# A change to a kernel

A Trainium2 kernel in raw Bass. Each change is traced through the code before it is run; then its result is given, and at the end why.

## The inputs

From the reference program:

~~~python
kernel_name = 'mk_flamingo_gated_d1_seqx_r4_5f485a'
~~~

The reference program's inputs, by name, type and shape:

~~~text
x: float32 [4, 512, 1024]
ctx_4096: float32 [4, 64, 1024]
g_xattn: float32 [1]
g_ffn: float32 [1]
L0_xattn_Wq: float32 [4096, 1024]
L0_xattn_Wk: float32 [1024, 1024]
L0_xattn_Wv: float32 [1024, 1024]
L0_xattn_Wd: float32 [1024, 4096]
L0_ffn_w_gate: float32 [512, 1024]
L0_ffn_s_wgate: float32 [512]
L0_ffn_w_up: float32 [512, 1024]
L0_ffn_s_wup: float32 [512]
L0_ffn_w_down: float32 [1024, 512]
L0_ffn_s_wdown: float32 [1024]
L0_ffn_inv_gate: float32 [1024]
L0_ffn_inv_up: float32 [1024]
L0_ffn_inv_inter: float32 [512]
~~~

## The kernel

This version passes the check below. Parts that the changes do not touch are left out, as marked.

~~~python
from contextlib import ExitStack
import numpy as np
import concourse.bass as bass
from concourse import mybir
F32 = mybir.dt.float32
F32R = mybir.dt.float32r
BF16 = mybir.dt.bfloat16
ACT = mybir.ActivationFunctionType
ALU = mybir.AluOpType
AX_X = mybir.AxisListType.X
P = 128
BATCH, SEQ, DIM = 4, 512, 1024
HEADS, KV_HEADS, HD, KEYS = 32, 8, 128, 64
FFN = 512
HALVES = 2
EC = DIM // P
FC = FFN // P
HTOK = BATCH * SEQ // HALVES
HTILES = HTOK // P
TILES = HALVES * HTILES
PTILES = SEQ // P
HKEYS = BATCH * KEYS // HALVES
PAIRS = HEADS // 2
UPP = HTILES // 2
GROUPS = KV_HEADS
UPG = 2 * UPP
UNITS = PAIRS * UPP
CH = 512
KVC = 256
KVB = 2 * DIM // KVC
SMALL = 3 * KVB + 12
GAP = 19328 - 17408 - 1024 - 18
SCALE = float(HD) ** -0.5
EPS = 1e-5
MAGIC = 12582912.0
QMAX = 127.0
LIMIT = 10.0
MASKED = -3.0e38
C_ID, C_COS, C_SIN, C_MASK, C_KCOS, C_KSIN = 0, 128, 128 + 4 * 128, 128 + 8 * 128, 192 + 8 * 128, 320 + 8 * 128
C_ATT = C_KCOS
C_ALL = C_KSIN + 128
def constants():
# ... lines 43 to 48 left out
    t[:, C_ID:C_ID + P] = np.eye(P, dtype=f)
    t[:, C_COS:C_SIN] = cos.reshape(PTILES, P, HD).transpose(1, 0, 2).reshape(P, -1)
    t[:, C_SIN:C_MASK] = sin.reshape(PTILES, P, HD).transpose(1, 0, 2).reshape(P, -1)
    t[:, C_MASK:C_KCOS] = np.where(np.arange(KEYS)[None, :] <= np.arange(P)[:, None], 0.0, MASKED)
    t[:, C_KCOS:C_KSIN] = np.tile(cos[:KEYS], (2, 1))
    t[:, C_KSIN:] = np.tile(sin[:KEYS], (2, 1))
    return t
def gated_block(nc, x, ctx_t, g_att, g_ffn, wq_t, wk_t, wv_t, wd_t, wg_t, wu_t, wo_t,
                s_gate, s_up, s_down, inv_gate, inv_up, inv_inter, consts, out):
    kv_dram = nc.dram_tensor("kv_scratch", (HALVES * GROUPS, P, 4, HKEYS), F32, kind="Internal").ap()
    x1_dram = nc.dram_tensor("x1_scratch", (TILES, P, DIM), F32, kind="Internal").ap()
    root = ExitStack()
    with root:
        def sem(name):
            return root.enter_context(nc.semaphore(name))
        def sb(stack, name, shape, dt):
            return stack.enter_context(nc.sbuf_tensor(name, [P] + shape, dt))
        cst = sb(root, "cst", [C_ATT], F32)
        eps = sb(root, "eps", [1], F32)
# ... lines 68 to 76 left out
        psum = root.enter_context(nc.psum_tensor("psum", [P, 8 * CH], F32))
        def bank(b, n=1):
            return psum[:, b * CH:(b + n) * CH]
        with ExitStack() as s:
            kcst = sb(s, "kcst", [C_ALL - C_ATT], F32)
            ctx = sb(s, "ctx", [EC, BATCH * KEYS], F32)
            ctx_hi = sb(s, "ctx_hi", [EC, BATCH * KEYS], F32R)
            ctx_lo = sb(s, "ctx_lo", [EC, BATCH * KEYS], F32R)
            kv_w = sb(s, "kv_w", [2, EC, KVC], F32)
            kv_hi = sb(s, "kv_hi", [2, EC, KVC], F32R)
            kv_lo = sb(s, "kv_lo", [2, EC, KVC], F32R)
            kv_a = sb(s, "kv_a", [KVC], F32)
            kv_b = sb(s, "kv_b", [KVC], F32)
            kv_all = sb(s, "kv_all", [2, GROUPS, 2, BATCH * KEYS], F32R)
        with ExitStack() as s:
            pt_hi = sb(s, "pt_hi", [2, 2, P], F32R)
            pt_lo = sb(s, "pt_lo", [2, 2, P], F32R)
            with ExitStack() as over:
                xp_a = sb(over, "xp_a", [2, DIM], F32)
            vw_hi = sb(s, "vw_hi", [2, 2, DIM], F32R)
            with ExitStack() as over:
                xp_b = sb(over, "xp_b", [2, DIM], F32)
            vw_lo = sb(s, "vw_lo", [2, 2, DIM], F32R)
            k_t = sb(s, "k_t", [2, HKEYS], F32R)
            v_t = sb(s, "v_t", [2, HKEYS + KEYS], F32R)
            q_hi = sb(s, "q_hi", [4, P], F32R)
            q_lo = sb(s, "q_lo", [4, P], F32R)
            prob = sb(s, "prob", [4, KEYS], F32)
            xt_hi = sb(s, "xt_hi", [EC, HTOK], F32R)
            xt_lo = sb(s, "xt_lo", [EC, HTOK], F32R)
            wq_hi = sb(s, "wq_hi", [2, EC * 256], F32R)
            wq_lo = sb(s, "wq_lo", [2, EC * 256], F32R)
            wd_hi = sb(s, "wd_hi", [4, CH], F32R)
            wd_lo = sb(s, "wd_lo", [4, CH], F32R)
            wq_st = sb(s, "wq_st", [2, CH], F32)
            wd_st = sb(s, "wd_st", [2, CH], F32)
            rot = sb(s, "rot", [2, CH], F32)
            red = sb(s, "red", [3, 4], F32)
# ... lines 115 to 143 left out
            v_su = sb(s, "v_su", [FFN], F32)
# ... lines 145 to 149 left out
        kv_ps, kv_dve, kv_tp, kv_out, kv_out_lo = sem("kv_ps"), sem("kv_dve"), sem("kv_tp"), sem("kv_out"), sem("kv_out_lo")
        kv_store = sem("kv_store")
        x_in = [sem(f"x_in{t}") for t in range(HTILES)]
        xs_in = [sem("xs_in0"), sem("xs_in1")]
        xl_in = [sem(f"xl_in{t}") for t in range(HTILES)]
        part_done, stat_done, root_done, small_done, xn_done = sem("part_done"), sem("stat_done"), sem("root_done"), sem("small_done"), sem("xn_done")
        xt_ps, xt_hi_done, xt_lo_done = sem("xt_ps"), sem("xt_hi_done"), sem("xt_lo_done")
        wq_in = [sem("wq_in0"), sem("wq_in1")]
        wd_in = [sem("wd_in0"), sem("wd_in1")]
        wq_hi_done, wq_lo_done = sem("wq_hi_done"), sem("wq_lo_done")
        wd_hi_done, wd_lo_done = sem("wd_hi_done"), sem("wd_lo_done")
        k_in, v_in = sem("k_in"), sem("v_in")
        q_done, rope_mul, rope_done, qt_ps, q_hi_done, q_lo_done = sem("q_done"), sem("rope_mul"), sem("rope_done"), sem("qt_ps"), sem("q_hi_done"), sem("q_lo_done")
        s_done, mask_done, max_done, sub_done, exp_done = sem("s_done"), sem("mask_done"), sem("max_done"), sem("sub_done"), sem("exp_done")
        sum_done, rcp_done, p_done = sem("sum_done"), sem("rcp_done"), sem("p_done")
        pt_ps, pt_hi_done, pt_lo_done = sem("pt_ps"), sem("pt_hi_done"), sem("pt_lo_done")
        vw_ps, vw_hi_done, vw_lo_done = sem("vw_ps"), sem("vw_hi_done"), sem("vw_lo_done")
        o_ps, o_done = sem("o_ps"), sem("o_done")
        x1_store = sem("x1_store")
        fw_in = [sem("fw_in0"), sem("fw_in1"), sem("fw_in2")]
        fv_in, fw_done = sem("fv_in"), sem("fw_done")
        xa_in = [sem("xa_in0"), sem("xa_in1")]
# ... lines 172 to 181 left out
        Q_BANK, T_BANK, S_BANK, O_BANK, V_BANK = 0, 2, 3, 4, 6
        scores = bank(S_BANK)[:, 0:2 * P]
# ... lines 184 to 188 left out
        def taken(tile):
            return stat_order.index(tile) + 1
        def rows_of(half, t):
            if half == 0 or t < 2 or t >= 6:
                return xn[:, t % 2, :]
            return (xp_a if t < 4 else xp_b)[:, t % 2, :]
        def w_view(t):
            return t[:, :, :].rearrange("p b (c n) -> p b c n", n=256)
        block = root.enter_context(nc.Block())
        @block.sync
        def _(sp):
            sp.dma_start(ctx[:, :, :], ctx_t).then_inc(ctx_in, 16)
            def stat_rows(t):
                if t >= 2:
                    sp.wait_ge(part_done, taken(HTILES + t - 2))
                sp.dma_start(xn[:, t % 2, :], x[HTILES + t, :, :]).then_inc(xs_in[t % 2], 16)
            for b in range(KVB):
                w, n = (wk_t, b) if b < KVB // 2 else (wv_t, b - KVB // 2)
                if b >= 2:
                    sp.wait_ge(kv_hi_done, b - 1)
                    sp.wait_ge(kv_lo_done, b - 1)
                sp.dma_start(kv_w[:, b % 2, :, :], w[:, :, n * KVC:(n + 1) * KVC]).then_inc(kv_in[b % 2], 16)
                if b == 0:
                    sp.dma_start(cst[:, :], consts[:, 0:C_ATT]).then_inc(cst_in, 16)
# ... lines 213 to 222 left out
            stat_rows(6)
            stat_rows(7)
            for k in range(2, 4):
                sp.wait_ge(wq_hi_done, k - 1)
                sp.wait_ge(wq_lo_done, k - 1)
                sp.dma_start(wq_st[:, k % 2, :], wq_t[0, :, k * CH:(k + 1) * CH]).then_inc(wq_in[k % 2], 16)
                sp.wait_ge(wd_hi_done, k - 1)
                sp.wait_ge(wd_lo_done, k - 1)
                sp.dma_start(wd_st[:, k % 2, :], wd_t[0, :, k * CH:(k + 1) * CH]).then_inc(wd_in[k % 2], 16)
            for kind in range(2):
                sp.wait_ge(kv_out, KVB * (kind + 1))
                sp.wait_ge(kv_out_lo, KVB * (kind + 1))
                for h in range(HALVES):
                    for part in range(2):
                        sp.dma_start(kv_dram[h * GROUPS:(h + 1) * GROUPS, :, 2 * kind + part, :].rearrange("g p k -> p g k"),
                                     kv_all[:, kind, :, part, h * HKEYS:(h + 1) * HKEYS].bitcast(F32)).then_inc(kv_store, 16)
            sp.wait_ge(kv_store, 16 * 8)
            def load_v(group):
                sp.dma_start(v_t[:, :, 0:HKEYS].bitcast(F32), kv_dram[group, :, 2:4, :]).then_inc(v_in, 16)
                sp.dma_start(v_t[:, :, HKEYS:].bitcast(F32), kv_dram[group, :, 2:4, 0:KEYS]).then_inc(v_in, 16)
            def load_w(st, w, hi_done, lo_done, w_in, pair, k, pair_row):
                n = 4 * pair + k
                sp.wait_ge(hi_done, n - 1)
                sp.wait_ge(lo_done, n - 1)
                sp.dma_start(st[:, k % 2, :], w[pair_row, :, k * CH:(k + 1) * CH]).then_inc(w_in[k % 2], 16)
            load_v(0)
            for half in range(HALVES):
                with sp.Fori(0, GROUPS) as g:
                    for s in range(UPG):
                        par, dt = s // UPP, s % UPP
                        pair = half * PAIRS + g * 2 + (par + 1)
                        nxt = (g * 2 + par + 1) % PAIRS
                        load_w(wq_st, wq_t, wq_hi_done, wq_lo_done, wq_in, pair, dt, nxt)
                        if dt >= 2:
                            load_w(wd_st, wd_t, wd_hi_done, wd_lo_done, wd_in, pair, 2 * dt - 4, nxt)
                            load_w(wd_st, wd_t, wd_hi_done, wd_lo_done, wd_in, pair, 2 * dt - 3, nxt)
                        if s == 0:
                            sp.wait_ge(vw_ps, g * 8 + (half * GROUPS * 8 + 2))
                            sp.dma_start(k_t[:, :, :].bitcast(F32), kv_dram[g + half * GROUPS, :, 0:2, :]).then_inc(k_in, 16)
                        if s == 6:
                            sp.wait_ge(vw_ps, g * 8 + (half * GROUPS * 8 + 8))
                            load_v((g + (half * GROUPS + 1)) % (HALVES * GROUPS))
                if half == 0:
                    for t in range(2):
                        sp.dma_start(xn[:, t, :], x[HTILES + t, :, :]).then_inc(xl_in[t], 16)
                    sp.wait_ge(o_ps, (UNITS - UPP) * 4)
                    for t in range(2, 6):
                        dst = xp_a if t < 4 else xp_b
# ... lines 271 to 274 left out
                    for t in range(HTILES):
                        sp.wait_ge(x1_store, 16 * HTILES)
                        sp.wait_ge(part_done, TILES + t + 1)
                        sp.dma_start(acc[:, t, :], x[HTILES + t, :, :]).then_inc(x_in[t], 16)
            sp.wait_ge(q_done, HALVES * UNITS)
            for w in (wq_in, wd_in):
                for k in range(2):
                    sp.wait_ge(w[k], 16 * 2 * (HALVES * PAIRS + 1))
            sp.wait_ge(wq_hi_done, 4 * (HALVES * PAIRS + 1))
            sp.wait_ge(wq_lo_done, 4 * (HALVES * PAIRS + 1))
            sp.wait_ge(wd_hi_done, 4 * (HALVES * PAIRS + 1))
            sp.wait_ge(wd_lo_done, 4 * (HALVES * PAIRS + 1))
            for n, w in enumerate((wg_t, wu_t)):
                sp.dma_start(w_st[:, n, :], w).then_inc(fw_in[n], 16)
            sp.dma_start(w_st[:, 2, :], wo_t).then_inc(fw_in[2], 16)
            sp.wait_ge(qt_ps, HALVES * UNITS)
            for dst, src in ((v_ig, inv_gate), (v_iu, inv_up), (v_sd, s_down), (v_ii, inv_inter), (v_sg, s_gate), (v_su, s_up)):
                sp.dma_start(dst[:, :], src.partition_broadcast(P)).then_inc(fv_in, 16)
            sp.wait_ge(x1_store, TILES * 16)
            sp.wait_ge(part_done, 2 * TILES)
            sp.wait_ge(v_in, 32 * (HALVES * GROUPS + 1))
            for k in range(2):
                sp.dma_start(xa[:, k, :], x1_dram[k, :, :]).then_inc(xa_in[k], 16)
            def run(i, todo, there):
                for s in todo:
                    if there(s):
                        sp.wait_ge(y_done, i * 2 + (s + 1))
                        sp.dma_start(xa[:, s % 2, :], x1_dram[(i * 2 + (s + 2)) % TILES, :, :]).then_inc(xa_in[s % 2], 16)
                    if there(s - 2):
                        if there(s - 4):
                            sp.wait_ge(sum2_done, i * 2 + (s - 3))
                        sp.dma_start(xb[:, s % 2, :], x1_dram[i * 2 + (s - 2), :, :]).then_inc(xb_in[s % 2], 16)
                    if there(s - 3):
                        sp.wait_ge(sum2_done, i * 2 + (s - 2))
                        sp.dma_start(out[i * 2 + (s - 3), :, :], res[:, (s - 3) % 2, :]).then_inc(out_store[(s - 3) % 2], 16)
# ... lines 310 to 317 left out
        def _(pe):
            def three(dst, a_hi, a_lo, b_hi, b_lo, start, stop):
                pe.matmul(dst, a_hi, b_hi, start=start, stop=False)
                pe.matmul(dst, a_hi, b_lo, start=False, stop=False)
                return pe.matmul(dst, a_lo, b_hi, start=False, stop=stop)
            pe.wait_ge(ctx_hi_done, 1)
            pe.wait_ge(ctx_lo_done, 1)
            pe.wait_ge(cst_in, 16)
            def kv_turn(m):
                pe.wait_ge(kv_dve, m + 1)
                if m >= 2:
                    pe.wait_ge(kv_out, m - 1)
                    pe.wait_ge(kv_out_lo, m - 1)
                for j in range(2):
                    ins = pe.transpose(bank(2 + m % 2)[:, j * P:(j + 1) * P], kv_a[:, j * P:(j + 1) * P], ident)
                ins.then_inc(kv_tp, 1)
            for b in range(KVB):
                pe.wait_ge(kv_hi_done, b + 1)
                pe.wait_ge(kv_lo_done, b + 1)
                for kt in range(2):
                    m = 2 * b + kt
                    for ec in range(EC):
                        cols = slice(kt * P, (kt + 1) * P)
                        ins = three(bank(m % 2)[:, 0:KVC], ctx_hi[:, ec, cols], ctx_lo[:, ec, cols],
                                    kv_hi[:, b % 2, ec, :], kv_lo[:, b % 2, ec, :], ec == 0, ec == EC - 1)
                    ins.then_inc(kv_ps, 1)
                    if m >= 1:
                        kv_turn(m - 1)
            kv_turn(2 * KVB - 1)
            for half in range(HALVES):
                for t in range(HTILES):
# ... lines 349 to 352 left out
                    for ec in range(EC):
                        ins = pe.transpose(bank(6 * (t % 2), 2)[:, ec * P:(ec + 1) * P],
                                           rows_of(half, t)[:, ec * P:(ec + 1) * P], ident)
                    ins.then_inc(xt_ps, 1)
                pe.wait_ge(xt_hi_done, half * HTILES + HTILES)
                pe.wait_ge(xt_lo_done, half * HTILES + HTILES)
                def run(base, pair0, todo, there):
                    def queries(s, part):
                        par, dt = (s // UPP) % 2, s % UPP
                        t, e0 = part // 2, 4 * (part % 2)
                        if part == 0:
# ... lines 364 to 366 left out
                            if there(s - 2):
                                pe.wait_ge(rope_mul, base + (s - 1))
                        cols = slice((2 * dt + t) * P, (2 * dt + t + 1) * P)
                        dst = bank(Q_BANK + s % 2)[:, t * 256:(t + 1) * 256]
# ... lines 371 to 373 left out
                        if part == 3:
                            ins.then_inc(q_done, 1)
                    def turn_queries(n):
                        pe.wait_ge(rope_done, base + (n + 1))
                        for j in range(4):
                            ins = pe.transpose(bank(T_BANK)[:, j * P:(j + 1) * P], rot[:, 0, j * P:(j + 1) * P], ident)
                        ins.then_inc(qt_ps, 1)
                    def score(n):
                        bl = (n % UPP) // 2
                        if n % UPG == 0:
                            pe.wait_ge(k_in, (base + n) * 2 + 16)
                        pe.wait_ge(q_hi_done, base + (n + 1))
                        pe.wait_ge(q_lo_done, base + (n + 1))
                        for t in range(2):
                            for hd in range(2):
                                at = hd if bl == 0 else 1 - hd
                                keys = slice(bl * KEYS, (bl + 1) * KEYS)
                                ins = three(scores[:, t * P + at * KEYS:t * P + (at + 1) * KEYS], q_hi[:, 2 * t + hd, :],
                                            q_lo[:, 2 * t + hd, :], k_t[:, 0, keys], k_t[:, 1, keys], True, True)
                        ins.then_inc(s_done, 1)
                    def turn_probs(n):
                        pe.wait_ge(p_done, base + (n + 1))
                        for t in range(2):
                            ins = pe.transpose(p_turned[:, t * P:(t + 1) * P],
                                               prob[:, 2 * t:2 * t + 2, :].rearrange("p a b -> p (a b)"), ident)
                        ins.then_inc(pt_ps, 1)
                    def outputs(n, c):
                        par, bl, t, nn = (n // UPP) % 2, (n % UPP) // 2, c // 2, c % 2
                        if c == 0:
                            pe.wait_ge(pt_hi_done, base + (n + 1))
                            pe.wait_ge(pt_lo_done, base + (n + 1))
                            if n % UPP == 0:
                                pe.wait_ge(vw_hi_done, (pair0 + n // UPP) * 8 + 8)
                                pe.wait_ge(vw_lo_done, (pair0 + n // UPP) * 8 + 8)
                        if there(n - 1) or c >= 2:
                            pe.wait_ge(o_done, (base + n) * 4 + (c - 1))
                        cols = slice(nn * CH, (nn + 1) * CH)
                        three(bank(O_BANK + c % 2), pt_hi[:, n % 2, t, :], pt_lo[:, n % 2, t, :],
                              vw_hi[:, par, bl, cols], vw_lo[:, par, bl, cols], True, True).then_inc(o_ps, 1)
                    def values(s, hd):
                        par, n = (s // UPP) % 2, s % UPP
                        k = 2 * n + hd
                        if s % UPG == 0 and hd == 0:
                            pe.wait_ge(v_in, (base + s) * 4 + 32)
                        pe.wait_ge(wd_hi_done, (pair0 + s // UPP) * 4 + (k + 1))
                        pe.wait_ge(wd_lo_done, (pair0 + s // UPP) * 4 + (k + 1))
# ... lines 420 to 423 left out
                        three(bank(V_BANK + hd), v_t[:, 0, keys], v_t[:, 1, keys], wd_hi[:, k, :],
                              wd_lo[:, k, :], True, True).then_inc(vw_ps, 1)
                    for s in todo:
                        q, v = there(s), there(s) and s % UPP < 2
# ... lines 428 to 457 left out
            def ffn(i, todo, there):
                for s in todo:
# ... lines 460 to 467 left out
                    if there(s - 1):
# ... lines 469 to 474 left out
                        for ec in range(EC):
                            ins = pe.matmul(bank(5), qu[:, 1 - k, ec, :], wu[:, ec, :], start=(ec == 0), stop=(ec == EC - 1))
                        ins.then_inc(gu_ps, 1)
                    if there(s - 2):
                        pe.wait_ge(ci_done, i * 2 + (s - 1))
                        if there(s - 3):
                            pe.wait_ge(r_done, i * 2 + (s - 2))
                        for c in range(FC):
                            ins = pe.transpose(bank(6)[:, c * P:(c + 1) * P], xi[:, k, c * P:(c + 1) * P], ident)
                        ins.then_inc(ti_ps, 1)
                    if there(s):
                        pe.wait_ge(cg_done, i * 2 + (s + 1))
                        for ec in range(EC):
                            ins = pe.transpose(bank(0, 2)[:, ec * P:(ec + 1) * P], xg[:, k, ec * P:(ec + 1) * P], ident)
                        ins.then_inc(tg_ps, 1)
                        pe.wait_ge(cu_done, i * 2 + (s + 1))
                        for ec in range(EC):
                            ins = pe.transpose(bank(2, 2)[:, ec * P:(ec + 1) * P], xu[:, k, ec * P:(ec + 1) * P], ident)
                        ins.then_inc(tu_ps, 1)
            pe.wait_ge(fw_done, 3)
            ffn(0, range(4), lambda n: n >= 0)
            with pe.Fori(2, TILES // 2) as i:
                ffn(i, range(2), lambda n: True)
            ffn(0, range(TILES, TILES + 3), lambda n: n < TILES)
        @block.scalar
        def _(act):
            act.wait_ge(gate_in, 32)
            act.activation(gates[:, :], gates[:, :], ACT.Tanh).then_inc(gate_done, 1)
            act.wait_ge(ctx_in, 16)
            act.activation(ctx_hi[:, :, :], ctx[:, :, :], ACT.Copy).then_inc(ctx_hi_done, 1)
            def kv_copy(m):
                b, kt = m // 2, m % 2
                g0 = 2 * (b % (KVB // 2))
                act.wait_ge(kv_tp, m + 1)
                act.activation(kv_all[:, b // (KVB // 2), g0:g0 + 2, 0, kt * P:(kt + 1) * P],
                               bank(2 + m % 2)[:, 0:KVC].rearrange("p (g k) -> p g k", g=2), ACT.Copy).then_inc(kv_out, 1)
            def split_wq(slot, k, count):
                act.wait_ge(wq_in[k % 2], count * 16)
                act.activation(wq_hi[:, slot, k * CH:(k + 1) * CH], wq_st[:, k % 2, :], ACT.Copy).then_inc(wq_hi_done, 1)
            def split_wd(k, count):
                act.wait_ge(wd_in[k % 2], count * 16)
                act.activation(wd_hi[:, k, :], wd_st[:, k % 2, :], ACT.Copy).then_inc(wd_hi_done, 1)
            for b in range(KVB):
                act.wait_ge(kv_in[b % 2], 16 * (b // 2 + 1))
                if b >= 2:
                    act.wait_ge(kv_ps, 2 * (b - 1))
                act.activation(kv_hi[:, b % 2, :, :], kv_w[:, b % 2, :, :], ACT.Copy).then_inc(kv_hi_done, 1)
                if b >= 2:
                    kv_copy(2 * (b - 2))
                    kv_copy(2 * (b - 2) + 1)
            for m in range(2 * KVB - 4, 2 * KVB):
                kv_copy(m)
            for k in range(4):
                split_wq(0, k, k // 2 + 1)
                split_wd(k, k // 2 + 1)
            act.wait_ge(eps_set, 1)
            def root(n):
                act.wait_ge(stat_done, TILES * n)
                act.activation(newton[:, 0, :], mv[:, :, 1], ACT.Sqrt, bias=eps[:, 0:1]).then_inc(root_done, 1)
            root(1)
            act.wait_ge(kv_store, 16 * 8)
            for half in range(HALVES):
                for t in range(HTILES):
                    act.wait_ge(xt_ps, half * HTILES + t + 1)
                    act.activation(xt_hi[:, :, t * P:(t + 1) * P],
                                   bank(6 * (t % 2), 2).rearrange("p (c n) -> p c n", c=EC), ACT.Copy).then_inc(xt_hi_done, 1)
                def run(base, pair0, todo, there):
                    def copy_values(s, hd):
                        par, n = (s // UPP) % 2, s % UPP
                        if n == 0 and hd == 0 and there(s - UPG):
                            act.wait_ge(o_ps, (base + (s - UPP)) * 4)
                        act.wait_ge(vw_ps, (pair0 + s // UPP) * 4 + (2 * n + hd + 1))
                        cols = slice(n * CH, (n + 1) * CH)
                        for bl in range(2):
                            rows = slice(64 * ((hd + bl) % 2), 64 * ((hd + bl) % 2) + 64)
                            act.activation(vw_hi[rows, par, bl, cols], bank(V_BANK + hd)[rows, :], ACT.Copy).then_inc(vw_hi_done, 1)
                    for s in todo:
                        par, dt = (s // UPP) % 2, s % UPP
# ... lines 553 to 555 left out
                        if there(s):
                            if dt == 0 and there(s - UPP):
                                act.wait_ge(q_done, base + s)
                            split_wq(1 - par, dt, nxt * 2 + (dt // 2 + 1))
                        if there(s) and dt >= 2:
                            for k in (2 * dt - 4, 2 * dt - 3):
                                act.wait_ge(vw_ps, (pair0 + s // UPP) * 4 + (k + 1))
                                split_wd(k, nxt * 2 + (k // 2 + 1))
                        if there(s - 2):
                            act.wait_ge(pt_ps, base + (s - 1))
                            act.activation(pt_hi[:, s % 2, :, :], p_turned.rearrange("p (t n) -> p t n", t=2), ACT.Copy).then_inc(pt_hi_done, 1)
                        if there(s - 1):
                            act.wait_ge(qt_ps, base + s)
                            act.activation(q_hi[:, :, :], bank(T_BANK).rearrange("p (j n) -> p j n", j=4), ACT.Copy).then_inc(q_hi_done, 1)
                        if there(s - 1):
                            act.wait_ge(sub_done, base + s)
                            act.activation(prob[:, :, :], prob[:, :, :], ACT.Exp, scale=SCALE).then_inc(exp_done, 1)
                        if there(s) and dt < 2:
                            copy_values(s, 1)
                run(half * UNITS, half * PAIRS, range(UPG), lambda n: n >= 0)
                with act.Fori(1, GROUPS) as g:
                    run(g * UPG + half * UNITS, g * 2 + half * PAIRS, range(UPG), lambda n: True)
                run(half * UNITS, half * PAIRS, range(UNITS, UNITS + 3), lambda n: n < UNITS)
# ... lines 579 to 582 left out
            act.wait_ge(fw_in[0], 16)
            act.activation(wg[:, :, :].rearrange("p c n -> p (c n)"), w_st[:, 0, :], ACT.Copy).then_inc(fw_done, 1)
            act.wait_ge(small_done, SMALL)
            def ffn(i, todo, there):
                for s in todo:
# ... lines 588 to 596 left out
                    if there(s) and s == 1 and not there(-1):
                        act.wait_ge(fw_in[2], 16)
                        act.activation(wo[:, :, :].rearrange("p c n -> p (c n)"), w_st[:, 2, :], ACT.Copy).then_inc(fw_done, 1)
                    if there(s - 3):
                        act.wait_ge(ti_ps, i * 2 + (s - 2))
                        act.activation(qi[:, (s - 3) % 2, :, :].rearrange("p c n -> p (c n)"), bank(6), ACT.Copy, bias=-MAGIC).then_inc(qi_done, 1)
                    if there(s - 1):
                        act.wait_ge(tg_ps, i * 2 + s)
# ... lines 605 to 623 left out
            def lower(dst, full, hi, done):
                pool.tensor_tensor(dst, full, hi.bitcast(F32), ALU.subtract).then_inc(done, 1)
            pool.wait_ge(ctx_hi_done, 1)
            lower(ctx_lo[:, :, :], ctx[:, :, :], ctx_hi[:, :, :], ctx_lo_done)
            def split_wq(slot, k, done):
                pool.wait_ge(wq_hi_done, done)
                cols = slice(k * CH, (k + 1) * CH)
                lower(wq_lo[:, slot, cols], wq_st[:, k % 2, :], wq_hi[:, slot, cols], wq_lo_done)
            def split_wd(k, done):
                pool.wait_ge(wd_hi_done, done)
                lower(wd_lo[:, k, :], wd_st[:, k % 2, :], wd_hi[:, k, :], wd_lo_done)
# ... lines 635 to 638 left out
                def run(base, pair0, todo, there):
                    for s in todo:
                        par, dt = (s // UPP) % 2, s % UPP
                        if there(s - 1):
                            pool.wait_ge(rope_mul, base + s)
                            pool.tensor_tensor(rot[:, 0, :], rot[:, 0, :], rot[:, 1, :], ALU.add).then_inc(rope_done, 1)
                        if there(s):
                            split_wq(1 - par, dt, (pair0 + (s // UPP + 1)) * 4 + (dt + 1))
                        if there(s) and dt >= 2:
                            for k in (2 * dt - 4, 2 * dt - 3):
                                split_wd(k, (pair0 + (s // UPP + 1)) * 4 + (k + 1))
# ... lines 650 to 678 left out
        def _(dve):
            dve.memset(eps[:, 0:1], EPS).then_inc(eps_set, 1)
            def lower(dst, full, hi, done):
                dve.tensor_tensor(dst, full, hi.bitcast(F32), ALU.subtract).then_inc(done, 1)
            dve.wait_ge(kcst_in, 16)
# ... lines 684 to 686 left out
            def kv_rows(m):
                nonlocal chain
                dve.wait_ge(kv_ps, m + 1)
                if m >= 1:
                    dve.wait_ge(kv_tp, m)
                if m >= KVB:
                    dve.tensor_copy(kv_a[:, :], bank(m % 2)[:, 0:KVC]).then_inc(kv_dve, 1)
                    return
                src, a, b = (v.rearrange("p (g d) -> p g d", g=2) for v in (bank(m % 2)[:, 0:KVC], kv_a[:, :], kv_b[:, :]))
                dve.tensor_tensor(a, src, kcos, ALU.mult).then_inc(small_done, 1)
                for d, e in ((slice(0, 64), slice(64, 128)), (slice(64, 128), slice(0, 64))):
                    dve.tensor_tensor(b[:, :, d], src[:, :, e], ksin[:, :, d], ALU.mult).then_inc(small_done, 1)
                chain += 3
                dve.wait_ge(small_done, chain)
                dve.tensor_tensor(kv_a[:, :], kv_a[:, :], kv_b[:, :], ALU.add).then_inc(kv_dve, 1)
            def kv_low(m):
                b, kt = m // 2, m % 2
                g0, cols = 2 * (b % (KVB // 2)), slice(kt * P, (kt + 1) * P)
                dve.wait_ge(kv_out, m + 1)
                kind = b // (KVB // 2)
                lower(kv_all[:, kind, g0:g0 + 2, 1, cols], bank(2 + m % 2)[:, 0:KVC].rearrange("p (g k) -> p g k", g=2),
                      kv_all[:, kind, g0:g0 + 2, 0, cols], kv_out_lo)
            def statistics(parts, src):
                for n in range(2):
                    ins = dve.bn_stats(stat[:, 2 * parts + n, :], src[:, n * CH:(n + 1) * CH])
                ins.then_inc(part_done, 1)
            def aggregate(t):
                dve.bn_aggr(mv[:, t, :], stat[:, 2 * t:2 * t + 2, :]).then_inc(stat_done, 1)
            def reciprocal_root(n, done, at):
                dve.wait_ge(root_done, n)
                dve.reciprocal(newton[:, 1, :], newton[:, 0, :]).then_inc(small_done, 1)
                dve.wait_ge(small_done, at + 1)
                dve.tensor_tensor(newton[:, 2, :], newton[:, 1, :], newton[:, 1, :], ALU.mult).then_inc(small_done, 1)
                dve.wait_ge(small_done, at + 2)
                dve.scalar_tensor_tensor(out=newton[:, 2, :], in0=mv[:, :, 1], scalar=eps[:, 0:1], in1=newton[:, 2, :],
                                         op0=ALU.add, op1=ALU.mult).then_inc(small_done, 1)
                dve.wait_ge(small_done, at + 3)
                dve.tensor_scalar(newton[:, 2, :], newton[:, 2, :], -0.5, 1.5, ALU.mult, ALU.add).then_inc(small_done, 1)
                dve.wait_ge(small_done, at + 4)
                dve.tensor_tensor(done, newton[:, 1, :], newton[:, 2, :], ALU.mult).then_inc(small_done, 1)
            def row_statistics(tile):
                if tile < HTILES:
                    dve.wait_ge(x_in[tile], 16)
                    statistics(tile, acc[:, tile, :])
                else:
                    dve.wait_ge(xs_in[tile % 2], 16 * ((tile - HTILES) // 2 + 1))
                    statistics(tile, xn[:, tile % 2, :])
            for b in range(KVB + 1):
                if b < KVB:
                    dve.wait_ge(kv_hi_done, b + 1)
                    if b >= 2:
                        dve.wait_ge(kv_ps, 2 * (b - 1))
                    lower(kv_lo[:, b % 2, :, :], kv_w[:, b % 2, :, :], kv_hi[:, b % 2, :, :], kv_lo_done)
                for m in (2 * b - 2, 2 * b - 1):
                    if m >= 0:
                        kv_rows(m)
                    if m >= 2:
                        kv_low(m - 2)
                if b >= 1:
                    row_statistics(b - 1)
                if b >= 3:
                    row_statistics(HTILES + b - 3)
            kv_low(2 * KVB - 2)
            kv_low(2 * KVB - 1)
            row_statistics(TILES - 2)
            row_statistics(TILES - 1)
# ... lines 753 to 757 left out
            reciprocal_root(1, rstd1[:, :], 3 * KVB + 1)
            dve.wait_ge(small_done, 3 * KVB + 6)
            for half in range(HALVES):
                def normalise(t):
                    tile = half * HTILES + t
                    if half == 0:
                        if t >= 2:
                            dve.wait_ge(xt_ps, t - 1)
                        src = acc[:, t, :]
                    else:
                        dve.wait_ge(xl_in[t], 16)
                        src = rows_of(half, t)
                    dve.tensor_scalar(rows_of(half, t), src, mean1[:, tile:tile + 1], rstd1[:, tile:tile + 1],
                                      ALU.subtract, ALU.mult).then_inc(xn_done, 1)
# ... lines 772 to 782 left out
                def run(base, pair0, todo, there):
# ... lines 784 to 798 left out
                    def softmax_a(n):
                        dve.wait_ge(s_done, base + (n + 1))
                        if n % 2 == 0:
                            view = scores[:, 0:P].rearrange("p (h k) -> p h k", h=2)
                            dve.tensor_tensor(view, view, cst[:, C_MASK:C_MASK + KEYS].unsqueeze(1).broadcast_to([P, 2, KEYS]),
                                              ALU.add).then_inc(mask_done, 1)
                            dve.wait_ge(mask_done, pair0 * 2 + (n // 2 + 1))
                        view = scores.rearrange("p (s k) -> p s k", s=4)
                        dve.tensor_reduce(red[:, 0, :], view, AX_X, ALU.max).then_inc(max_done, 1)
                        dve.wait_ge(max_done, base + (n + 1))
                        dve.tensor_tensor(prob[:, :, :], view, red[:, 0, :].unsqueeze(2).broadcast_to([P, 4, KEYS]),
                                          ALU.subtract).then_inc(sub_done, 1)
                    def softmax_b(n):
                        dve.wait_ge(exp_done, base + (n + 1))
                        dve.tensor_reduce(red[:, 1, :], prob[:, :, :], AX_X, ALU.add).then_inc(sum_done, 1)
                        dve.wait_ge(sum_done, base + (n + 1))
                        dve.reciprocal(red[:, 2, :], red[:, 1, :]).then_inc(rcp_done, 1)
                        dve.wait_ge(rcp_done, base + (n + 1))
                        dve.scalar_tensor_tensor(out=prob[:, :, :], in0=prob[:, :, :], scalar=gates[:, 0:1],
                                                 in1=red[:, 2, :].unsqueeze(2).broadcast_to([P, 4, KEYS]),
                                                 op0=ALU.mult, op1=ALU.mult).then_inc(p_done, 1)
                    def add(n, c):
                        tile, cols = 2 * (n % UPP) + c // 2, slice((c % 2) * CH, (c % 2 + 1) * CH)
                        dve.wait_ge(o_ps, (base + n) * 4 + (c + 1))
                        src = bank(O_BANK + c % 2)
                        if n < UPP and first and c % 2 == 0:
                            dve.wait_ge(x_in[tile], 16 * (half + 1))
                        dve.tensor_tensor(acc[:, tile, cols], src, acc[:, tile, cols], ALU.add).then_inc(o_done, 1)
                    def low_values(s, hd):
                        par, n = (s // UPP) % 2, s % UPP
                        cols = slice(n * CH, (n + 1) * CH)
                        for bl in range(2):
                            rows = slice(64 * ((hd + bl) % 2), 64 * ((hd + bl) % 2) + 64)
                            dve.wait_ge(vw_hi_done, (pair0 + s // UPP) * 8 + (4 * n + 2 * hd + bl + 1))
                            lower(vw_lo[rows, par, bl, cols], bank(V_BANK + hd)[rows, :], vw_hi[rows, par, bl, cols], vw_lo_done)
                    first = not there(-1)
                    for s in todo:
                        v = there(s) and s % UPP < 2
                        if there(s - 1):
                            rope(s - 1)
                        if there(s - 2):
                            softmax_b(s - 2)
                        if there(s - 3):
                            add(s - 3, 1)
                            add(s - 3, 2)
                        if there(s - 2):
                            dve.wait_ge(pt_hi_done, base + (s - 1))
                            lower(pt_lo[:, s % 2, :, :], p_turned.rearrange("p (t n) -> p t n", t=2), pt_hi[:, s % 2, :, :], pt_lo_done)
                        if there(s - 1):
                            dve.wait_ge(q_hi_done, base + s)
                            lower(q_lo[:, :, :], bank(T_BANK).rearrange("p (j n) -> p j n", j=4), q_hi[:, :, :], q_lo_done)
                        if there(s - 3):
                            add(s - 3, 3)
                        if v:
                            low_values(s, 0)
                        if there(s - 1):
                            softmax_a(s - 1)
                        if there(s - 2):
                            add(s - 2, 0)
                        if v:
# ... lines 859 to 862 left out
                run(half * UNITS, half * PAIRS, range(UNITS, UNITS + 3), lambda n: n < UNITS)
            dve.wait_ge(o_done, HALVES * UNITS * 4)
            for t in range(HTILES):
                statistics(HTILES + t, acc[:, t, :])
# ... lines 867 to 871 left out
            reciprocal_root(2, rstd2[:, :], at)
            dve.wait_ge(small_done, at + 5)
            dve.scalar_tensor_tensor(out=shift2[:, :], in0=mv[:, :, 0], scalar=-1.0, in1=rstd2[:, :],
                                     op0=ALU.mult, op1=ALU.mult).then_inc(small_done, 1)
# ... lines 876 to 935 left out
def kernel(x, ctx_4096, g_xattn, g_ffn, L0_xattn_Wq, L0_xattn_Wk, L0_xattn_Wv, L0_xattn_Wd, L0_ffn_w_gate, L0_ffn_s_wgate,
# ... lines 937 to 939 left out
    def rows(w, n):
        return np.ascontiguousarray(np.asarray(w).T.reshape(n, P, -1).transpose(1, 0, 2))
# ... lines 942 to 955 left out
    aps = [nc.dram_tensor(f"in_{n}", v.shape, mybir.dt.from_np(v.dtype), kind="ExternalInput").ap() for n, v in a.items()]
    out = nc.dram_tensor("out_x", (TILES, P, DIM), F32, kind="ExternalOutput").ap()
# ... lines 958 to 961 left out
~~~

## The check

Each version is built for the chip and then run in the instruction-level simulator with its race detector on. The run must end, and the outputs must be finite and agree with the reference within bounds. A version can fail by a data race, a semaphore race, a deadlock, NaN or inf, wrong values, a read of memory that it has not written, or a refusal by the build. The simulator fills memory that was never written with NaN and refuses most reads of bytes that still belong to an earlier tile.

## Change 1, to the kernel above

~~~diff
--- before.py
+++ after.py
@@ -55,7 +55,7 @@
     return t
 def gated_block(nc, x, ctx_t, g_att, g_ffn, wq_t, wk_t, wv_t, wd_t, wg_t, wu_t, wo_t,
                 s_gate, s_up, s_down, inv_gate, inv_up, inv_inter, consts, out):
-    kv_dram = nc.dram_tensor("kv_scratch", (HALVES * GROUPS, P, 4, HKEYS), F32, kind="Internal").ap()
+    kv_dram = nc.dram_tensor("kv_scratch", (HALVES * GROUPS, P, 3, HKEYS), F32, kind="Internal").ap()
     x1_dram = nc.dram_tensor("x1_scratch", (TILES, P, DIM), F32, kind="Internal").ap()
     root = ExitStack()
     with root:
@@ -87,7 +87,8 @@
             kv_lo = sb(s, "kv_lo", [2, EC, KVC], F32R)
             kv_a = sb(s, "kv_a", [KVC], F32)
             kv_b = sb(s, "kv_b", [KVC], F32)
-            kv_all = sb(s, "kv_all", [2, GROUPS, 2, BATCH * KEYS], F32R)
+            k_all = sb(s, "k_all", [GROUPS, BATCH * KEYS], F32)
+            v_all = sb(s, "v_all", [2, GROUPS, BATCH * KEYS], F32R)
         with ExitStack() as s:
             pt_hi = sb(s, "pt_hi", [2, 2, P], F32R)
             pt_lo = sb(s, "pt_lo", [2, 2, P], F32R)
@@ -97,10 +98,9 @@
             with ExitStack() as over:
                 xp_b = sb(over, "xp_b", [2, DIM], F32)
             vw_lo = sb(s, "vw_lo", [2, 2, DIM], F32R)
-            k_t = sb(s, "k_t", [2, HKEYS], F32R)
+            k_t = sb(s, "k_t", [HKEYS], F32)
             v_t = sb(s, "v_t", [2, HKEYS + KEYS], F32R)
-            q_hi = sb(s, "q_hi", [4, P], F32R)
-            q_lo = sb(s, "q_lo", [4, P], F32R)
+            q_t = sb(s, "q_t", [4, P], F32)
             prob = sb(s, "prob", [4, KEYS], F32)
             xt_hi = sb(s, "xt_hi", [EC, HTOK], F32R)
             xt_lo = sb(s, "xt_lo", [EC, HTOK], F32R)
@@ -159,7 +159,7 @@
         wq_hi_done, wq_lo_done = sem("wq_hi_done"), sem("wq_lo_done")
         wd_hi_done, wd_lo_done = sem("wd_hi_done"), sem("wd_lo_done")
         k_in, v_in = sem("k_in"), sem("v_in")
-        q_done, rope_mul, rope_done, qt_ps, q_hi_done, q_lo_done = sem("q_done"), sem("rope_mul"), sem("rope_done"), sem("qt_ps"), sem("q_hi_done"), sem("q_lo_done")
+        q_done, rope_mul, rope_done, qt_ps, qt_done = sem("q_done"), sem("rope_mul"), sem("rope_done"), sem("qt_ps"), sem("qt_done")
         s_done, mask_done, max_done, sub_done, exp_done = sem("s_done"), sem("mask_done"), sem("max_done"), sem("sub_done"), sem("exp_done")
         sum_done, rcp_done, p_done = sem("sum_done"), sem("rcp_done"), sem("p_done")
         pt_ps, pt_hi_done, pt_lo_done = sem("pt_ps"), sem("pt_hi_done"), sem("pt_lo_done")
@@ -229,17 +229,20 @@
                 sp.wait_ge(wd_hi_done, k - 1)
                 sp.wait_ge(wd_lo_done, k - 1)
                 sp.dma_start(wd_st[:, k % 2, :], wd_t[0, :, k * CH:(k + 1) * CH]).then_inc(wd_in[k % 2], 16)
-            for kind in range(2):
-                sp.wait_ge(kv_out, KVB * (kind + 1))
-                sp.wait_ge(kv_out_lo, KVB * (kind + 1))
+            def store(part, src):
                 for h in range(HALVES):
-                    for part in range(2):
-                        sp.dma_start(kv_dram[h * GROUPS:(h + 1) * GROUPS, :, 2 * kind + part, :].rearrange("g p k -> p g k"),
-                                     kv_all[:, kind, :, part, h * HKEYS:(h + 1) * HKEYS].bitcast(F32)).then_inc(kv_store, 16)
-            sp.wait_ge(kv_store, 16 * 8)
+                    sp.dma_start(kv_dram[h * GROUPS:(h + 1) * GROUPS, :, part, :].rearrange("g p k -> p g k"),
+                                 src[:, :, h * HKEYS:(h + 1) * HKEYS]).then_inc(kv_store, 16)
+            sp.wait_ge(kv_out, KVB)
+            store(0, k_all[:, :, :])
+            sp.wait_ge(kv_out, 2 * KVB)
+            store(1, v_all[:, 0, :, :].bitcast(F32))
+            sp.wait_ge(kv_out_lo, KVB)
+            store(2, v_all[:, 1, :, :].bitcast(F32))
+            sp.wait_ge(kv_store, 16 * 6)
             def load_v(group):
-                sp.dma_start(v_t[:, :, 0:HKEYS].bitcast(F32), kv_dram[group, :, 2:4, :]).then_inc(v_in, 16)
-                sp.dma_start(v_t[:, :, HKEYS:].bitcast(F32), kv_dram[group, :, 2:4, 0:KEYS]).then_inc(v_in, 16)
+                sp.dma_start(v_t[:, :, 0:HKEYS].bitcast(F32), kv_dram[group, :, 1:3, :]).then_inc(v_in, 16)
+                sp.dma_start(v_t[:, :, HKEYS:].bitcast(F32), kv_dram[group, :, 1:3, 0:KEYS]).then_inc(v_in, 16)
             def load_w(st, w, hi_done, lo_done, w_in, pair, k, pair_row):
                 n = 4 * pair + k
                 sp.wait_ge(hi_done, n - 1)
@@ -258,7 +261,7 @@
                             load_w(wd_st, wd_t, wd_hi_done, wd_lo_done, wd_in, pair, 2 * dt - 3, nxt)
                         if s == 0:
                             sp.wait_ge(vw_ps, g * 8 + (half * GROUPS * 8 + 2))
-                            sp.dma_start(k_t[:, :, :].bitcast(F32), kv_dram[g + half * GROUPS, :, 0:2, :]).then_inc(k_in, 16)
+                            sp.dma_start(k_t[:, :], kv_dram[g + half * GROUPS, :, 0, :]).then_inc(k_in, 16)
                         if s == 6:
                             sp.wait_ge(vw_ps, g * 8 + (half * GROUPS * 8 + 8))
                             load_v((g + (half * GROUPS + 1)) % (HALVES * GROUPS))
@@ -327,7 +330,8 @@
                 pe.wait_ge(kv_dve, m + 1)
                 if m >= 2:
                     pe.wait_ge(kv_out, m - 1)
-                    pe.wait_ge(kv_out_lo, m - 1)
+                    if m - 2 >= KVB:
+                        pe.wait_ge(kv_out_lo, m - 1 - KVB)
                 for j in range(2):
                     ins = pe.transpose(bank(2 + m % 2)[:, j * P:(j + 1) * P], kv_a[:, j * P:(j + 1) * P], ident)
                 ins.then_inc(kv_tp, 1)
@@ -382,14 +386,13 @@
                         bl = (n % UPP) // 2
                         if n % UPG == 0:
                             pe.wait_ge(k_in, (base + n) * 2 + 16)
-                        pe.wait_ge(q_hi_done, base + (n + 1))
-                        pe.wait_ge(q_lo_done, base + (n + 1))
+                        pe.wait_ge(qt_done, base + (n + 1))
                         for t in range(2):
                             for hd in range(2):
                                 at = hd if bl == 0 else 1 - hd
                                 keys = slice(bl * KEYS, (bl + 1) * KEYS)
-                                ins = three(scores[:, t * P + at * KEYS:t * P + (at + 1) * KEYS], q_hi[:, 2 * t + hd, :],
-                                            q_lo[:, 2 * t + hd, :], k_t[:, 0, keys], k_t[:, 1, keys], True, True)
+                                ins = pe.matmul(scores[:, t * P + at * KEYS:t * P + (at + 1) * KEYS], q_t[:, 2 * t + hd, :],
+                                                k_t[:, keys], start=True, stop=True)
                         ins.then_inc(s_done, 1)
                     def turn_probs(n):
                         pe.wait_ge(p_done, base + (n + 1))
@@ -504,9 +507,9 @@
             act.activation(ctx_hi[:, :, :], ctx[:, :, :], ACT.Copy).then_inc(ctx_hi_done, 1)
             def kv_copy(m):
                 b, kt = m // 2, m % 2
-                g0 = 2 * (b % (KVB // 2))
+                g0, cols = 2 * (b % (KVB // 2)), slice(kt * P, (kt + 1) * P)
                 act.wait_ge(kv_tp, m + 1)
-                act.activation(kv_all[:, b // (KVB // 2), g0:g0 + 2, 0, kt * P:(kt + 1) * P],
+                act.activation(k_all[:, g0:g0 + 2, cols] if m < KVB else v_all[:, 0, g0:g0 + 2, cols],
                                bank(2 + m % 2)[:, 0:KVC].rearrange("p (g k) -> p g k", g=2), ACT.Copy).then_inc(kv_out, 1)
             def split_wq(slot, k, count):
                 act.wait_ge(wq_in[k % 2], count * 16)
@@ -532,7 +535,7 @@
                 act.wait_ge(stat_done, TILES * n)
                 act.activation(newton[:, 0, :], mv[:, :, 1], ACT.Sqrt, bias=eps[:, 0:1]).then_inc(root_done, 1)
             root(1)
-            act.wait_ge(kv_store, 16 * 8)
+            act.wait_ge(kv_store, 16 * 6)
             for half in range(HALVES):
                 for t in range(HTILES):
                     act.wait_ge(xt_ps, half * HTILES + t + 1)
@@ -566,7 +569,7 @@
                             act.activation(pt_hi[:, s % 2, :, :], p_turned.rearrange("p (t n) -> p t n", t=2), ACT.Copy).then_inc(pt_hi_done, 1)
                         if there(s - 1):
                             act.wait_ge(qt_ps, base + s)
-                            act.activation(q_hi[:, :, :], bank(T_BANK).rearrange("p (j n) -> p j n", j=4), ACT.Copy).then_inc(q_hi_done, 1)
+                            act.activation(q_t[:, :, :], bank(T_BANK).rearrange("p (j n) -> p j n", j=4), ACT.Copy).then_inc(qt_done, 1)
                         if there(s - 1):
                             act.wait_ge(sub_done, base + s)
                             act.activation(prob[:, :, :], prob[:, :, :], ACT.Exp, scale=SCALE).then_inc(exp_done, 1)
@@ -703,9 +706,8 @@
                 b, kt = m // 2, m % 2
                 g0, cols = 2 * (b % (KVB // 2)), slice(kt * P, (kt + 1) * P)
                 dve.wait_ge(kv_out, m + 1)
-                kind = b // (KVB // 2)
-                lower(kv_all[:, kind, g0:g0 + 2, 1, cols], bank(2 + m % 2)[:, 0:KVC].rearrange("p (g k) -> p g k", g=2),
-                      kv_all[:, kind, g0:g0 + 2, 0, cols], kv_out_lo)
+                lower(v_all[:, 1, g0:g0 + 2, cols], bank(2 + m % 2)[:, 0:KVC].rearrange("p (g k) -> p g k", g=2),
+                      v_all[:, 0, g0:g0 + 2, cols], kv_out_lo)
             def statistics(parts, src):
                 for n in range(2):
                     ins = dve.bn_stats(stat[:, 2 * parts + n, :], src[:, n * CH:(n + 1) * CH])
@@ -740,7 +742,7 @@
                 for m in (2 * b - 2, 2 * b - 1):
                     if m >= 0:
                         kv_rows(m)
-                    if m >= 2:
+                    if m - 2 >= KVB:
                         kv_low(m - 2)
                 if b >= 1:
                     row_statistics(b - 1)
@@ -844,9 +846,6 @@
                         if there(s - 2):
                             dve.wait_ge(pt_hi_done, base + (s - 1))
                             lower(pt_lo[:, s % 2, :, :], p_turned.rearrange("p (t n) -> p t n", t=2), pt_hi[:, s % 2, :, :], pt_lo_done)
-                        if there(s - 1):
-                            dve.wait_ge(q_hi_done, base + s)
-                            lower(q_lo[:, :, :], bank(T_BANK).rearrange("p (j n) -> p j n", j=4), q_hi[:, :, :], q_lo_done)
                         if there(s - 3):
                             add(s - 3, 3)
                         if v:
~~~

### Trace

1. Hunks in order.
   - `kv_scratch` goes from 4 planes to 3.
   - `kv_all` becomes `k_all` (F32) and `v_all`.
   - `k_t` becomes a single F32 plane, and `q_hi`/`q_lo` become `q_t` (F32).
   - `q_hi_done`/`q_lo_done` become `qt_done`.
   - The stores go from eight to six, with new waits on `kv_out` and `kv_out_lo`.
   - `load_v` reads planes 1:3, and the `k_t` load reads plane 0.
   - `kv_turn` waits for `kv_out_lo` only from m=10.
   - `score` is one F32 matmul instead of three.
   - `kv_copy` picks its destination, and ACT waits for `kv_store` 96.
   - ACT writes `q_t`.
   - `kv_low` runs only for m>=8, and the DVE `q_lo` block is removed.

2. Projection counts. KVB = 2*1024/256 = 8, so m runs 0..15.
   - ACT increments `kv_out` once per m. `kv_out` 8 means all K is copied, 16 means V is too.
   - DVE runs `kv_low(8)` at m=10 through `kv_low(13)` in the loop, then 14 and 15 after it. `kv_out_lo` ends at 8, which matches `sp.wait_ge(kv_out_lo, KVB)`.
   - `store` issues two DMAs three times, so `kv_store` reaches 96 and both waits of 16*6 are met.

3. Can `kv_turn` overwrite bank 2 or 3 too early? For m=2..9 the previous user, m-2 <= 7, is read by ACT alone, and `kv_out >= m-1` covers it. For m=10, `kv_out >= 9` and `kv_out_lo >= 1` cover ACT's copy and DVE's `kv_low(8)`. For m=15, `kv_out_lo >= 6` means `kv_low(13)`. `kv_a` is still guarded by `dve.wait_ge(kv_tp, m)`. No cycle appears: `kv_low(m-2)` waits for a copy whose transpose precedes `kv_turn(m)`.

4. DRAM planes. Plane 0 is K from `k_all`, and planes 1 and 2 are V high and low. `load_v` reads 1:3, and `k_t` reads 0 with shape [128,128]. All loads follow `kv_store >= 96` on SP, so every byte is written first.

5. Operand legality. `q_t` and `k_t` are both F32, and each matmul output is 64 columns in PSUM with `start=True`. The Trainium skill says matmul may clear bits over the bank, but each score group is a single matmul, so nothing accumulates across the clears. Shapes fit.

6. Removed DVE block: what else did `dve.wait_ge(q_hi_done, base + s)` protect? `rot` is rewritten by `rope(s)` in trip s+1, after PE transposed unit s-1. DVE still passes `softmax_a(s-1)` in trip s, where `s_done >= base+s`. `score(s-1)` waits for `qt_done`, hence for those transposes. That ordering survives. T_BANK now has ACT as its only reader, and `score` waits `qt_done` for it. The exact PE step order is left out; completion order of matmuls on TensorE is program order by the Trainium skill.

7. Attention addresses, bytes per partition above the common base, old and new.
   - Unchanged: `pt_hi`, `pt_lo` to 4096; `vw_hi` to 20480; `vw_lo` to 36864.
   - Old: `k_t` to 37888, `v_t` 39424, `q_hi`/`q_lo` 43520, `prob` 44544, `xt_hi` 77312, `xt_lo` 110080, `wq_hi` 126464, `wq_lo` 142848, `wd_hi` 151040, `wd_lo` 159232, `wq_st` 163328, `wd_st` 167424, `rot` 171520, `red` 171568.
   - New: `k_t` to 37376, `v_t` 38912, `q_t` 40960, `prob` 41984, `xt_hi` 74752, `xt_lo` 107520, `wq_hi` 123904, `wq_lo` 140288, `wd_hi` 148480, `wd_lo` 156672, `wq_st` 160768, `wd_st` 164864, `rot` 168960, `red` 169008.
   Everything from `prob`'s end on drops by 2560 bytes.

8. Does the projection phase now collide with early attention writes? Its sizes are 1024, 3*8192, 3*16384, 2*1024, then 8192 and 16384: end 101376. `wq_hi` slot 0, written during projection, starts at 107520. Clear. `xt_hi` covers `kv_hi`/`kv_lo`, but ACT writes it after `kv_store >= 96`, which implies all matmuls, copies and lows finished.

9. Does the FFN phase still fit the waits? `GAP = 19328 - 17408 - 1024 - 18` is unchanged, and 19328 words is 77312 bytes, exactly the old start of `xt_lo`. So the FFN layout is pinned by hand to the old attention offsets, and the gap was not reduced by 640 words. The FFN declarations are partly left out, so the following positions are read from that constant and the waits.

10. `w_st` holds three matrices of 8*512 F32, 49152 bytes: about 77312 to 126464, nearly the old `xt_lo` plus `wq_hi`. Three bf16 matrices take 24576: to about 151040, nearly the old `wq_lo` plus `wd_hi`. Both regions, against the new offsets, still cover only `xt_lo`, `wq_*` and `wd_*`, and SP waits for `q_done` and all four split counters first. These loads close.

11. The six scale vectors follow. Three of 1024 and three of 512 F32 are 18432 bytes: about 151040 to 169472. In the old layout this covers `wd_lo`, `wq_st`, `wd_st` and about the first 2048 bytes of `rot`. This explains `sp.wait_ge(qt_ps, HALVES * UNITS)`: that wait releases `rot`, the last buffer touched. The printed `v_su = sb(s, "v_su", [FFN], F32)` is then about 167424 to 169472, and old `red`, at 171520, lay beyond it.

12. New `red` is 168960 to 169008, inside `v_su`. Is `red` idle when `v_su` is loaded? SP issues it after `qt_ps >= 128` and the earlier q and split counters. The last unit, n=63 of half 1, does `qt_ps`=128, then `qt_done`, `score`, and only then `dve.tensor_reduce(red[:, 0, :], ...)`, the sum into `red[:, 1, :]`, and the reciprocal into `red[:, 2, :]`. The x1_store and `part_done >= 2*TILES` waits, which would prove DVE finished, stand after the vector loads and before `xa` only. Nothing orders the `v_su` DMA with those DVE accesses.

13. Consequence: DMA write against DVE write and read of the same 48 bytes, and either the softmax statistics or twelve `s_up` scales can be damaged. The overlap does not depend on timing; only the damage does, and the race detector judges ordering.

14. Ranking. Projection counts, stores, banks and the `q_t` handshake close. The one fault is the 2560-byte shift without a matching move of the FFN area, bringing `red` under a load that waits only for `rot`. The forecast is a data race on SBUF between the last scale-vector load and the final softmax. The remaining doubt is that the FFN order is inferred from sizes, `GAP` and waits.

Verdict before the run: it fails with a data race (chance of passing: 20 in 100).

### Result

The version failed with a data race.

~~~text
RaceCondition: Single-core race (core 0)
WRITE(v_su) without proper synchronization with prior op WRITE(red) which is DVE instruction #2130, but this WRITE is only synchronized with DVE instructions through #2126. The current op is SDMA packets on HWDGE queue of SP (qSPDynamicHW) engines 0,1,2,3,4,5,6,7,8,9,10,11,12,13,14,15 (#373 on engine 0).
Prior Instruction I-7460 : DVE TensorReduce wait:S[s_done]>=128 out=[dt.float32@red_set:[[12, 128], [1, 4]]] in=[dt.float32@psum_set+1536:[[4096, 128], [64, 4], [1, 64]]] op=AluOpType.max axis=AxisListType.X  update:S[max_done]++1
Current Instruction I-456 :  SP DMACopy out=[dt.float32@v_su_set:[[512, 128], [1, 512]]] in=[dt.float32@in_s_up_set:[[0, 128], [1, 512]]] queue=qSPDynamicHW mode=Copy oob_is_err=True cce_op=AluOpType.bypass single_packet=False ant_dge_precooked=True  update:S[fv_in]+=16
~~~

## Trying a fix

Steps 9 to 12 found it: `WRITE(v_su)`, SP's I-456, lands on `red`, whose last `max` (I-7460, DVE #2130) is not covered by `qt_ps`; only #2126 is. The repair can restore the old placement, likely by shortening the `GAP` spacer by 640 words, which serves all FFN loads at once.

~~~diff
--- before.py
+++ after.py
@@ -30,5 +30,5 @@
 KVB = 2 * DIM // KVC
 SMALL = 3 * KVB + 12
-GAP = 19328 - 17408 - 1024 - 18
+GAP = 18688 - 17408 - 1024 - 18
 SCALE = float(HD) ** -0.5
 EPS = 1e-5
~~~

`GAP` becomes 238 words, still positive. The staged weights then start at about 74752, the start of the new `xt_lo`, and `v_su` ends at about 166912, below `red` at 168960, so every tile after the spacer meets its old neighbours again. The FFN tiles before it keep their addresses and should end at 73800, inside `xt_hi`. The risk is that `GAP` has another use in the left-out declarations, or that a tile before it meets a neighbour at a moved offset. Chance of passing: 87 in 100.

The patched version passed the check.

The pass bears out that `GAP` places `v_su`, which the try, like the trace, inferred from left-out declarations; the patched version was not run on a chip. It cures the fault by moving the load off `red` and adds no wait. It gives up no part of the change. That every tile after the spacer meets its old neighbours stays unprinted. The pad is still a hand-set number, so the next change of a buffer size needs it recounted.

## Why change 1 failed

The rule: a DMA may write bytes that another engine used only after a wait that covers that use, or it must land elsewhere. It comes from the code's layout and the message. Before the change placement alone protected these lines: `v_su` ended below `red`, and the `qt_ps` wait had only to release `rot`.

A chip could be harmed: the DMA and DVE write the same bytes with no semaphore between them, and the Trainium skill calls unsynced access to the same memory a real hazard. Which value survives is not run.

The trace in hindsight. Step 12 decided it, using the offsets of step 7 and the position of `v_su` from step 11; these hold.

Steps 9 to 11 rested on left-out declarations: the use of `GAP`, the bf16 weights and the order of the scale vectors were inferred. The message confirms that `v_su` overlaps `red`, and the pass of the patched version bears out that `GAP` places `v_su`; the exact order of the other vectors stays unprinted. No second fault was named.

To carry over. When a change resizes buffers below an area that a hand-set pad places over them, recompute the pad or extend the waits, and check that the waits before each load into that area release every buffer now underneath it.
